# A change to a kernel

A Trainium2 kernel in Tile for eight cores. Each change is traced through the code before it is run; then its result is given, and at the end why.

## The inputs

From the reference program:

~~~python
kernel_name = 'mk_cond_seq_d2_seqx_r2_2882f8'
~~~

The reference program's inputs, by name, type and shape, before any split over the cores:

~~~text
x: bfloat16 [2, 2048, 512]
cond_1024: bfloat16 [2, 512]
L0_cond_w_scale: bfloat16 [512, 512]
L0_cond_w_offset: bfloat16 [512, 512]
L0_cond_wq: bfloat16 [512, 512]
L0_cond_wk: bfloat16 [512, 512]
L0_cond_wv: bfloat16 [512, 512]
L0_cond_wo: bfloat16 [512, 512]
L0_cond_mlp_ln_scale: bfloat16 [512]
L0_cond_w1: bfloat16 [512, 2048]
L0_cond_w2: bfloat16 [2048, 512]
L1_cond_attention_weights: bfloat16 [512, 16]
L1_cond_temperature: bfloat16 [1, 1, 16]
L1_cond_values: bfloat16 [512, 16, 64]
L1_cond_operator: bfloat16 [1024, 512]
L1_cond_ff1: bfloat16 [1024, 512]
L1_cond_ff1_bias: bfloat16 [1, 1, 512]
L1_cond_ff2: bfloat16 [512, 512]
L1_cond_ff2_bias: bfloat16 [1, 1, 512]
L1_cond_ln_gamma: bfloat16 [512]
L1_cond_ln_beta: bfloat16 [512]
~~~

## The kernel

This version passes the check below.

~~~python
import numpy as np
import concourse.bass as bass
from concourse import mybir
dt = mybir.dt
F32, F16, BF16, I32 = dt.float32, dt.float16, dt.bfloat16, dt.int32
AF = mybir.ActivationFunctionType
ALU = mybir.AluOpType
AX = mybir.AxisListType
PSUM = bass.MemoryType.PSUM
GROUPS = [list(range(8))]
ET = mybir.EngineType
DELTA = 70.0
QSCALE = float(1.0 / np.sqrt(512.0))
GELU_C = float(np.sqrt(2.0 / np.pi))
def input_shard_spec():
    b = ("core_a",)
    h = ("core_b", "hbm")
    return {
        "x": (b, None, None),
        "cond_1024": (b, None),
        "L0_cond_wq": (None, h),
        "L0_cond_wk": (None, h),
        "L0_cond_wv": (None, h),
        "L1_cond_operator": (("core_a", "core_b", "hbm"), None),
    }
def _tables():
    f16 = np.float16
    inv = 10000.0 ** (-np.arange(0, 32, 2, dtype=np.float64) / 32)
    pos = (np.arange(4)[:, None, None] * 128 + np.arange(4)[None, :, None] * 512
           + np.arange(128)[None, None, :]).reshape(-1)
    grid = inv[:, None] * pos[None, :].astype(np.float64)
    cos = np.tile(np.repeat(np.cos(grid), 2, axis=0), (4, 1))
    sin = np.tile(np.repeat(np.sin(grid), 2, axis=0), (4, 1))
    cs = np.stack([cos, sin], axis=1).astype(f16)
    ident = np.eye(128, dtype=f16)
    rot = np.zeros((128, 128), f16)
    for i in range(0, 128, 2):
        rot[i + 1, i] = -1.0
        rot[i, i + 1] = 1.0
    tri = np.concatenate([np.triu(np.ones((128, 128))), np.ones((128, 128))], axis=1)
    c16 = np.concatenate([ident, rot, tri], axis=1).astype(f16)
    sel = np.zeros((16, 1024), f16)
    for h in range(16):
        sel[h, 64 * h:64 * h + 64] = 1.0
    percore = np.zeros((8, 128, 20), np.float32)
    for r in range(8):
        percore[r, :, 0:4] = (r % 4) * 512 + 1 + np.arange(4)[None, :] * 128 + np.arange(128)[:, None]
        for s in range(8):
            same = s // 4 == r // 4
            percore[r, :, 4 + s] = 1.0 if same and s < r else 0.0
            percore[r, :, 12 + s] = 0.0 if same else -3.0e38
    pads = np.zeros((2, 32, 4096), f16)
    pads[0, 0] = 1.0
    return cs, c16, sel, percore, pads
class Timeline:
    def __init__(self):
        self.at = {}
    def add(self, base, steps):
        for off, f in steps:
            self.at.setdefault(base + off, []).append(f)
    def run(self, hs):
        for f in self.at.pop(hs, []):
            f()
    def rest(self):
        for hs in sorted(self.at):
            self.run(hs)
def kernel(tc, ins, outs):
    nc = tc.nc
    out = outs[0]
    V, S, G, T, SY = nc.vector, nc.scalar, nc.gpsimd, nc.tensor, nc.sync
    cs_t, c16, sel, percore, pads_t = _tables()
    pads_d = nc.inline_tensor(pads_t, "pads_t")
    cs_d, c16_d = nc.inline_tensor(cs_t, "cs_t"), nc.inline_tensor(c16, "c16_t")
    sel_d, pc_d = nc.inline_tensor(sel, "sel_t"), nc.inline_tensor(percore, "pc_t")
    with (
        tc.sbuf_pool(name="w", bufs=1) as wp,
        tc.sbuf_pool(name="act", bufs=1) as ap,
        tc.sbuf_pool(name="tmp", bufs=2) as tp,
        tc.sbuf_pool(name="pt", bufs=3) as ptp,
        tc.tile_pool(name="ps_s", bufs=2, space=PSUM) as pss,
        tc.tile_pool(name="ps_y", bufs=1, space=PSUM) as psy,
        tc.tile_pool(name="ps_m", bufs=2, space=PSUM) as psm,
    ):
        def mps(dtype=F32):
            return psm.tile([128, 512], dtype, tag="m", name="m_ps")
        order = tc.manual_schedule(engines={ET.PE, ET.Activation, ET.DVE, ET.SP, ET.Pool})
        order.__enter__()
        xr = ins["x"][0].rearrange("(r c p) d -> c p r d", r=4, c=4, p=128)
        xall = ap.tile([128, 4, 4, 512], BF16, name="xall", tag="xt")
        xt = [xall[:, tb] for tb in range(4)]
        SY.dma_start(out=xt[0], in_=xr[0])
        wqkv = wp.tile([128, 4, 384], BF16, name="wqkv", tag="wqkv")
        condT = wp.tile([128, 4], BF16, name="condT")
        wso = wp.tile([128, 8, 512], BF16, name="wso", tag="wso")
        c16s = wp.tile([128, 512], F16, name="c16s")
        css = wp.tile([128, 2, 2048], F16, name="css", tag="cs")
        S.dma_start(out=condT[:], in_=ins["cond_1024"][0].rearrange("(t p) -> p t", p=128))
        S.dma_start(out=c16s[:], in_=c16_d[:])
        SY.dma_start(out=wso[:, 0:4, :], in_=ins["L0_cond_w_scale"].rearrange("(t p) n -> p t n", p=128))
        for i, n in enumerate(("k", "q", "v")):
            S.dma_start(out=wqkv[:, :, 128 * i:128 * i + 128],
                        in_=ins["L0_cond_w" + n].rearrange("(t p) n -> p t n", p=128))
        SY.dma_start(out=wso[:, 4:8, :], in_=ins["L0_cond_w_offset"].rearrange("(t p) n -> p t n", p=128))
        SY.dma_start(out=css[:, :, 0:512], in_=cs_d[:, :, 0:512])
        SY.dma_start(out=xt[1], in_=xr[1])
        for tb in range(2, 4):
            SY.dma_start(out=xt[tb], in_=xr[tb])
        for tb in range(1, 4):
            SY.dma_start(out=css[:, :, 512 * tb:512 * tb + 512], in_=cs_d[:, :, 512 * tb:512 * tb + 512])
        ident, rot, tri = c16s[:, 0:128], c16s[:, 128:256], c16s[:, 256:512]
        def loadw(ap_, shape, name, tag=None, pieces=1):
            t = wp.tile(shape, BF16, name=name, **({"tag": tag} if tag else {}))
            src, n = ap_.rearrange("(t p) n -> p t n", p=128), shape[1] // pieces
            return t, [lambda i=i: G.dma_start(out=t[:, n * i:n * i + n], in_=src[:, n * i:n * i + n])
                       for i in range(pieces)]
        def small_loads():
            d = {}
            steps = []
            for key, src, shape, tag, pieces in (
                    ("wo", ins["L0_cond_wo"], [128, 4, 512], None, 1),
                    ("w1", ins["L0_cond_w1"], [128, 4, 2048], "w1", 4),
                    ("w2", ins["L0_cond_w2"], [128, 16, 512], "w2", 4),
                    ("aw", ins["L1_cond_attention_weights"], [128, 4, 16], None, 1),
                    ("ff2", ins["L1_cond_ff2"], [128, 4, 512], None, 1)):
                d[key], st = loadw(src, shape, key, tag, pieces)
                steps += st
            d["sels"] = wp.tile([16, 1024], F16, name="sels")
            steps.append(lambda: G.dma_start(out=d["sels"][:], in_=sel_d[:]))
            def colvec(ap1, n, name):
                t = wp.tile([128, n], BF16, name=name)
                f = wp.tile([128, n], F32, name=name + "f")
                steps.append(lambda: G.dma_start(out=t[:], in_=ap1.rearrange("(t p) -> p t", p=128)))
                casts.append(lambda: G.tensor_copy(out=f[:], in_=t[:]))
                return f
            casts = []
            d["lnsc"] = colvec(ins["L0_cond_mlp_ln_scale"], 4, "lnsc")
            d["f1b"] = colvec(ins["L1_cond_ff1_bias"][0, 0], 4, "f1b")
            tmpb = wp.tile([128, 16], BF16, name="tmpb")
            steps.append(lambda: G.dma_start(out=tmpb[:], in_=ins["L1_cond_temperature"][0].broadcast_to([128, 16])))
            d["temp"] = tmpb
            rows = wp.tile([128, 3, 512], BF16, name="rows", tag="wqkv")
            def rowvec(ap1, i):
                steps.append(lambda: G.dma_start(
                    out=rows[:, i, :], in_=ap1.rearrange("(o n) -> o n", o=1).broadcast_to([128, 512])))
                return rows[:, i, :]
            d["f2b"] = rowvec(ins["L1_cond_ff2_bias"][0, 0], 0)
            d["gam"] = rowvec(ins["L1_cond_ln_gamma"], 1)
            d["bet"] = rowvec(ins["L1_cond_ln_beta"], 2)
            return d, steps + casts
        def late_loads(d):
            st = []
            def piece(i):
                if i == 0:
                    d["ff1"], a = loadw(ins["L1_cond_ff1"], [128, 8, 512], "ff1", "wso", 2)
                    d["val"], b = loadw(ins["L1_cond_values"].rearrange("d h k -> d (h k)"), [128, 4, 1024], "val",
                                        "cs", 2)
                    st.extend(a + b)
                st[i]()
            return [lambda i=i: piece(i) for i in range(4)]
        def sp_loads(d):
            pid = SY.partition_id()
            d["xo"] = ap.tile([128, 4, 512], BF16, name="xo")
            SY.dma_start(out=d["xo"][:], in_=ins["x"][0, bass.ds((pid % 4) * 512, 512), :]
                         .rearrange("(t p) d -> p t d", p=128))
            d["pcs"] = wp.tile([128, 20], F32, name="pcs")
            SY.dma_start(out=d["pcs"][:], in_=pc_d[bass.ds(pid, 1)].rearrange("a p f -> (a p) f"))
            d["opT"] = wp.tile([128, 4, 128], BF16, name="opT")
            SY.dma_start_transpose(out=d["opT"][:], in_=ins["L1_cond_operator"][:, :])
        gb = (V.partition_id() // 4) * 4
        ones = wp.tile([128, 32], BF16, name="ones")
        V.memset(ones[:], 1.0)
        eps5 = wp.tile([128, 1], F32, name="eps5")
        V.memset(eps5[:], 1e-5)
        eps6 = wp.tile([128, 1], F32, name="eps6")
        V.memset(eps6[:], 1e-6)
        kp = ap.tile([128, 2, 2048], F16, name="kp", tag="kp")
        qpall = ap.tile([128, 4, 2, 512], F16, name="qpall")
        qp = [qpall[:, j] for j in range(4)]
        for i, t in enumerate((kp, qpall)):
            for hh in range(2):
                G.dma_start(out=t[64 * hh + 32:64 * hh + 64].rearrange("p a b -> p (a b)" if i == 0 else "p a b c -> p (a b c)"),
                            in_=pads_d[i])
        ysend = [ap.tile([128, 8, 128], F16, name=f"ysend{j}") for j in range(2)] * 2
        yrecv = [ap.tile([128, 8, 128], F16, name=f"yrecv{j}") for j in range(4)]
        v16 = ap.tile([128, 16, 128], BF16, name="v16")
        def rsqrt_newton(dst, var, n, eps, its=2, V=V):
            v = tp.tile([128, n], F32, name="nw_v")
            i = tp.tile([128, n], I32, name="nw_i")
            a = tp.tile([128, n], F32, name="nw_a")
            nc.vector.tensor_scalar(v[:], var, eps, None, op0=ALU.add)
            nc.vector.tensor_single_scalar(i[:], v[:].bitcast(I32), 1, op=ALU.logical_shift_right)
            nc.vector.tensor_scalar(dst.bitcast(I32), i[:], -1, 1597463007, op0=ALU.mult, op1=ALU.add)
            for _ in range(its):
                V.tensor_tensor(out=a[:], in0=dst, in1=dst, op=ALU.mult)
                V.tensor_tensor(out=a[:], in0=a[:], in1=v[:], op=ALU.mult)
                V.tensor_scalar(a[:], a[:], -0.5, 1.5, op0=ALU.mult, op1=ALU.add)
                V.tensor_tensor(out=dst, in0=dst, in1=a[:], op=ALU.mult)
        D = {}
        xn, xnT = {}, {}
        def ln_dve_stats(tb):
            st = tp.tile([128, 4, 6], F32, name="st")
            mv = tp.tile([128, 4, 2], F32, name="mv")
            rstd = tp.tile([128, 4], F32, name="rstd")
            def stat(t):
                V.bn_stats(out=st[:, t, :], in_=xt[tb][:, t, :])
                V.bn_aggr(out=mv[:, t, :], in_=st[:, t, :])
            def fin():
                rsqrt_newton(rstd[:], mv[:, :, 1], 4, 1e-5)
                xn[tb] = tp.tile([128, 4, 512], F16, name="xn", tag="g4")
            def apply(t):
                V.tensor_scalar(xn[tb][:, t, :], xt[tb][:, t, :], mv[:, t, 0:1], rstd[:, t:t + 1],
                                op0=ALU.subtract, op1=ALU.mult)
            return ([lambda t=t: stat(t) for t in range(4)] + [fin]
                    + [lambda t=t: apply(t) for t in range(4)])
        def ln_early(tb, n_dve):
            st = tp.tile([128, 4, 6], F32, name="st")
            mv = tp.tile([128, 4, 2], F32, name="mv")
            sx = tp.tile([128, 4], F32, name="sx")
            sxx = tp.tile([128, 4], F32, name="sxx")
            m2 = tp.tile([128, 4], F32, name="m2")
            rstd = tp.tile([128, 4], F32, name="rstd")
            nmr = tp.tile([128, 4], F32, name="nmr")
            def stat(t):
                if t < n_dve:
                    V.bn_stats(out=st[:, t, :], in_=xt[tb][:, t, :])
                    V.bn_aggr(out=mv[:, t, :], in_=st[:, t, :])
                    return
                junk = tp.tile([128, 512], BF16, name="junk", tag="h2")
                S.activation(junk[:], xt[tb][:, t, :], AF.Copy, accum_out=sx[:, t:t + 1])
                S.activation(junk[:], xt[tb][:, t, :], AF.Square, accum_out=sxx[:, t:t + 1])
            def fin():
                c = slice(n_dve, 4)
                V.tensor_scalar(mv[:, c, 0], sx[:, c], 1.0 / 512, None, op0=ALU.mult)
                V.tensor_tensor(out=m2[:, c], in0=mv[:, c, 0], in1=mv[:, c, 0], op=ALU.mult)
                V.scalar_tensor_tensor(out=mv[:, c, 1], in0=sxx[:, c], scalar=1.0 / 512, in1=m2[:, c],
                                       op0=ALU.mult, op1=ALU.subtract)
                S.activation(rstd[:], mv[:, :, 1], AF.Sqrt, bias=eps5[:])
                V.reciprocal(out=rstd[:], in_=rstd[:])
                V.scalar_tensor_tensor(out=nmr[:], in0=mv[:, :, 0], scalar=-1.0, in1=rstd[:], op0=ALU.mult, op1=ALU.mult)
                xn[tb] = tp.tile([128, 4, 512], F16, name="xn", tag="g4")
            def apply(t, act):
                if act:
                    S.activation(xn[tb][:, t, :], xt[tb][:, t, :], AF.Identity, scale=rstd[:, t:t + 1],
                                 bias=nmr[:, t:t + 1])
                else:
                    V.tensor_scalar(xn[tb][:, t, :], xt[tb][:, t, :], mv[:, t, 0:1], rstd[:, t:t + 1],
                                    op0=ALU.subtract, op1=ALU.mult)
            return stat, fin, apply
        def xbar(tb):
            xnT[tb] = tp.tile([128, 4, 512], F16, name="xnT")
            for t in range(4):
                SY.dma_start_transpose(out=xnT[tb][:, :, 128 * t:128 * t + 128], in_=xn[tb][:, t, :])
        warm = wp.tile([128, 1], F32, name="warm")
        S.activation(warm[:], eps5[:], AF.Sqrt)
        stat0, fin0, apply0 = ln_early(0, 3)
        stat1, fin1, apply1 = ln_early(1, 0)
        for t in (3, 0, 1, 2):
            stat0(t)
        so_ps = mps()
        so = wp.tile([128, 8], F32, name="so")
        off16 = wp.tile([128, 4, 1], F16, name="off16")
        w16 = wp.tile([128, 4, 384], F16, name="w16")
        ob = wp.tile([128, 2], F32, name="ob")
        obv = wp.tile([128, 128], F32, name="obv")
        def cond_mm(i):
            for m in range(4):
                for k in range(4):
                    T.matmul(so_ps[:, 4 * i + m:4 * i + m + 1], lhsT=wso[:, 4 * i + k, 128 * m:128 * m + 128],
                             rhs=condT[:, k:k + 1], start=(k == 0), stop=(k == 3))
        cond_mm(0)
        fin0()
        for t in range(4):
            apply0(t, t == 3)
        V.tensor_copy(out=so[:, 0:4], in_=so_ps[:, 0:4])
        for k in range(4):
            V.tensor_scalar(w16[:, k, :], wqkv[:, k, :], so[:, k:k + 1], None, op0=ALU.mult)
        xnT[0] = tp.tile([128, 4, 512], F16, name="xnT")
        for d in range(4):
            tps = psy.tile([128, 512], F16, name="t_ps", tag=("z_ps" if d % 2 else "y_ps"))
            for t in range(4):
                T.transpose(tps[:, 128 * t:128 * t + 128], xn[0][:, t, 128 * d:128 * d + 128], ident)
            if d % 2:
                V.tensor_copy(out=xnT[0][:, d, :], in_=tps[:])
            else:
                S.copy(xnT[0][:, d, :], tps[:])
        cond_mm(1)
        V.tensor_copy(out=off16[:, :, 0], in_=so_ps[:, 4:8])
        ob_ps = mps()
        for i in range(2):
            for k in range(4):
                T.matmul(ob_ps[:, 128 + i:129 + i], lhsT=wqkv[:, k, 128 * i:128 * i + 128], rhs=off16[:, k, :],
                         start=(k == 0), stop=(k == 3))
        for k in range(4):
            T.matmul(ob_ps[:, 0:128], lhsT=off16[:, k, :].broadcast_to([128, 128]), rhs=wqkv[:, k, 256:384],
                     start=(k == 0), stop=(k == 3))
        V.tensor_copy(out=ob[:, 0:1], in_=ob_ps[:, 128:129])
        V.tensor_scalar(ob[:, 1:2], ob_ps[:, 129:130], QSCALE, None, op0=ALU.mult)
        V.tensor_copy(out=obv[:], in_=ob_ps[:, 0:128])
        def qkv(tb, early=False):
            blk = slice(512 * tb, 512 * tb + 512)
            raw = {}
            st = []
            def proj(i):
                ps = mps()
                for k in range(4):
                    T.matmul(ps[:], lhsT=w16[:, k, 128 * i:128 * i + 128], rhs=xnT[tb][:, k, :],
                             start=(k == 0), stop=(k == 3))
                raw[i] = tp.tile([128, 512], F16, name="raw", tag="u0")
                if early:
                    S.activation(raw[i][:], ps[:], AF.Identity, scale=QSCALE if i else 1.0, bias=ob[:, i:i + 1])
                else:
                    V.tensor_scalar(raw[i][:], ps[:], QSCALE if i else 1.0, ob[:, i:i + 1], op0=ALU.mult, op1=ALU.add)
            def rope(i):
                ps = mps()
                T.matmul(ps[:], lhsT=rot, rhs=raw[i][:], start=True, stop=True)
                t1 = tp.tile([128, 512], F16, name="t1", tag="u1")
                t2 = tp.tile([128, 512], F16, name="t2", tag="u2")
                (V if early else G).tensor_tensor(out=t1[:], in0=raw[i][:], in1=css[:, 0, blk], op=ALU.mult)
                V.tensor_tensor(out=t2[:], in0=ps[:], in1=css[:, 1, blk], op=ALU.mult)
                raw[i] = tp.tile([128, 512], F16, name="kq", tag="kq")
                V.tensor_tensor(out=raw[i][:], in0=t1[:], in1=t2[:], op=ALU.add)
            def pad(i, h):
                hh, p = h % 2, h // 2
                if i:
                    G.tensor_copy(out=qp[tb][64 * hh:64 * hh + 32, p, :], in_=raw[i][32 * h:32 * h + 32, :])
                else:
                    G.tensor_copy(out=kp[64 * hh:64 * hh + 32, p, blk], in_=raw[i][32 * h:32 * h + 32, :])
            vps = {}
            def vproj(t0):
                if t0 == 0:
                    vps[0] = mps()
                for t in (t0, t0 + 1):
                    for k in range(4):
                        T.matmul(vps[0][:, 128 * t:128 * t + 128], lhsT=xnT[tb][:, k, 128 * t:128 * t + 128],
                                 rhs=w16[:, k, 256:384], start=(k == 0), stop=(k == 3))
            def vout():
                V.tensor_tensor(out=v16[:, 4 * tb:4 * tb + 4, :], in0=vps[0][:].rearrange("p (a b) -> p a b", a=4),
                                in1=obv[:].rearrange("p (o b) -> p o b", o=1).broadcast_to([128, 4, 128]), op=ALU.add)
            def pads(i):
                for h in range(4):
                    if early and h < 3:
                        hh, p = h % 2, h // 2
                        dst = qp[tb][64 * hh:64 * hh + 32, p, :] if i else kp[64 * hh:64 * hh + 32, p, blk]
                        if h == 2 and i:
                            S.copy(dst, raw[i][32 * h:32 * h + 32, :])
                        else:
                            V.tensor_copy(out=dst, in_=raw[i][32 * h:32 * h + 32, :])
                    else:
                        pad(i, h)
            return [(0, lambda: proj(0)), (1, lambda: proj(1)), (2, lambda: rope(0)), (3, lambda: rope(1)),
                    (3, lambda: pads(0)), (4, lambda: vproj(0)), (5, lambda: vproj(2)), (5, vout), (5, lambda: pads(1))
                    ] if not early else [(0, lambda: proj(0)), (0, lambda: proj(1)), (0, lambda: rope(0)),
                                         (0, lambda: pads(0)), (0, lambda: rope(1)), (0, lambda: pads(1)),
                                         (0, lambda: vproj(0)), (0, lambda: vproj(2)), (0, vout)]
        def rowmax(j):
            mx = tp.tile([128, 4, 4], F32, name="mx")
            cn = tp.tile([128, 4, 4], F16, name="cn")
            def one(r, h):
                ps = mps()
                hh, p = h % 2, h // 2
                T.matmul(ps[:], lhsT=qp[j][64 * hh:64 * hh + 64, p, 128 * r:128 * r + 128],
                         rhs=kp[64 * hh:64 * hh + 64, p, 0:512], start=True, stop=True)
                V.reduce_max(mx[:, r, h:h + 1], ps[:], axis=AX.X)
            def fin():
                if j == 0:
                    cz = tp.tile([128, 4, 4, 32], F16, name="cz", tag="x1")
                    G.memset(cz[:], 0.0)
                    V.tensor_scalar(cz[:, :, :, 0], mx[:], -1.0, -DELTA, op0=ALU.mult, op1=ALU.add)
                    ps = mps()
                    for r in range(4):
                        T.matmul(ps[:, 128 * r:128 * r + 128], lhsT=cz[:, r].rearrange("p a b -> p (a b)"), rhs=ident,
                                 start=True, stop=True)
                    for h in range(4):
                        hh, p = h % 2, h // 2
                        (S.copy if p else V.tensor_copy)(qp[0][64 * hh + 32:64 * hh + 33, p, :], ps[32 * h:32 * h + 1, :])
                    return
                V.tensor_scalar(cn[:], mx[:], -1.0, -DELTA, op0=ALU.mult, op1=ALU.add)
                ps = mps()
                for r in range(4):
                    T.matmul(ps[0:4, 128 * r:128 * r + 128], lhsT=cn[:, r, :], rhs=ident, start=True, stop=True)
                crow = tp.tile([4, 512], F16, name="crow", tag="h2T")
                V.tensor_copy(out=crow[:], in_=ps[0:4, :])
                for h in range(4):
                    hh, p = h % 2, h // 2
                    SY.dma_start(out=qp[j][64 * hh + 32:64 * hh + 33, p, :], in_=crow[h:h + 1, :])
            return [lambda r=r, h=h: one(r, h) for h in range(4) for r in range(4)] + [fin]
        for _, f in qkv(0, early=True):
            f()
        for t in range(4):
            stat1(t)
        rm = rowmax(0)
        for f in rm[:8]:
            f()
        fin1()
        for t in range(4):
            apply1(t, True)
        xbar(1)
        for f in rm[8:]:
            f()
        S.activation(warm[:], eps5[:], AF.Exp)
        pts, ysum = {}, {}
        def scores(j, kt, p):
            if p == 0:
                pts[j, kt] = ptp.tile([128, 4, 512], BF16, name="pt")
            ps = pss.tile([128, 1024], F32, tag="s", name="s_ps")
            for hh in range(2):
                T.matmul(ps[:, 512 * hh:512 * hh + 512], lhsT=kp[64 * hh:64 * hh + 64, p, 128 * kt:128 * kt + 128],
                         rhs=qp[j][64 * hh:64 * hh + 64, p, :], start=True, stop=True)
            S.activation(pts[j, kt][:, 2 * p:2 * p + 2, :].rearrange("p a b -> p (a b)"), ps[:], AF.Exp)
        def pv(j, kt, which):
            if kt == 0 and which == 0:
                ysum[j] = (psy.tile([128, 512], F32, name="y_ps"), psy.tile([128, 512], F32, name="z_ps"))
            acc = ysum[j][which]
            for h in range(4):
                T.matmul(acc[32 * h:32 * h + 32, :], lhsT=(ones[:] if which else v16[:, kt, 32 * h:32 * h + 32]),
                         rhs=pts[j, kt][:, h, :], start=(kt == 0), stop=(kt == 15), tile_position=(0, 32 * h))
        st_ = {}
        def norm(j, last=False):
            y_ps, z_ps = ysum[j]
            rs = tp.tile([128, 512], F32, name="rs", tag="rs")
            ys = tp.tile([128, 512], F32, name="ys", tag="rs")
            def take():
                V.tensor_copy(out=rs[:], in_=z_ps[:])
                V.tensor_copy(out=ys[:], in_=y_ps[:])
            def piece(r):
                c = slice(128 * r, 128 * r + 128)
                V.reciprocal(out=rs[:, c], in_=rs[:, c])
            def scale(src):
                V.tensor_tensor(out=ysend[j][:, bass.ds(gb, 4), :], in0=src[:].rearrange("p (a b) -> p a b", a=4),
                                in1=rs[:].rearrange("p (a b) -> p a b", a=4), op=ALU.mult)
            if last:
                V.reciprocal(out=rs[:], in_=z_ps[:])
                scale(y_ps)
                send(j)
                return []
            take()
            return [(r, lambda r=r: piece(r)) for r in range(4)] + [(4, lambda: scale(ys)), (4, lambda: send(j))]
        def send(j):
            inc = cc.remote_dma_broadcast_einops(yrecv[j][:], ysend[j][:], remote_sem=cc.sems[j],
                                                 rearrange="R p S f -> S p R f")
            cc.wait_inc(cc.sems[j], inc, acquire=[yrecv[j][:]])
        x2b = ap.tile([128, 4, 512], BF16, name="x2b")
        x2T = ap.tile([128, 4, 512], BF16, name="x2T")
        att = ap.tile([128, 4, 16], F32, name="att")
        amax = ap.tile([16, 4], F32, name="amax")
        stat = ap.tile([128, 20], F32, name="stat")
        x2f = ap.tile([128, 4, 512], F16, name="x2f")
        def mlp(j, last):
            L = {}
            def s_wo():
                yT = tp.tile([128, 4, 128], F16, name="yT", tag="yT")
                V.tensor_copy(out=yT[:], in_=yrecv[j][:, bass.ds(gb, 4), :])
                ps = mps()
                for g in range(4):
                    T.matmul(ps[:], lhsT=yT[:, g, :], rhs=D["wo"][:, g, :], start=(g == 0), stop=(g == 3))
                L["x1"] = tp.tile([128, 512], F32, name="x1", tag="x1")
                V.tensor_tensor(out=L["x1"][:], in0=ps[:], in1=D["xo"][:, j, :], op=ALU.add)
            def s_ln():
                x1 = L["x1"]
                st2 = tp.tile([128, 6], F32, name="st2")
                mv2 = tp.tile([128, 2], F32, name="mv2")
                V.bn_stats(out=st2[:], in_=x1[:])
                V.bn_aggr(out=mv2[:], in_=st2[:])
                rstd2 = tp.tile([128, 1], F32, name="rstd2")
                if last:
                    S.activation(rstd2[:], mv2[:, 1:2], AF.Sqrt, bias=eps5[:])
                    V.reciprocal(out=rstd2[:], in_=rstd2[:])
                else:
                    rsqrt_newton(rstd2[:], mv2[:, 1:2], 1, 1e-5, V=G)
                L["mv"], L["rstd"] = mv2, rstd2
            def s_h2():
                x1, mv2, rstd2 = L["x1"], L["mv"], L["rstd"]
                L["x1f"] = tp.tile([128, 512], F32, name="x1f", tag="x1f")
                G.tensor_tensor(out=L["x1f"][:], in0=x1[:], in1=D["f2b"], op=ALU.add)
                L["h2"] = tp.tile([128, 512], F16, name="h2", tag="h2")
                V.tensor_scalar(L["h2"][:], x1[:], mv2[:, 0:1], rstd2[:], op0=ALU.subtract, op1=ALU.mult)
            def s_tr():
                tps = mps(F16)
                for d in range(4):
                    T.transpose(tps[:, 128 * d:128 * d + 128], L["h2"][:, 128 * d:128 * d + 128], ident)
                L["h2T"] = tp.tile([128, 4, 128], F16, name="h2T", tag="h2T")
                for d in range(4):
                    V.tensor_scalar(L["h2T"][:, d, :], tps[:, 128 * d:128 * d + 128], D["lnsc"][:, d:d + 1], None,
                                    op0=ALU.mult)
                L["gT"] = tp.tile([128, 16, 128], BF16, name="gT", tag="g4")
                if not last:
                    L["ub"] = tp.tile([128, 2048], F16, name="ub", tag="xnT")
            def s_w1(f4, half):
                if half == 0:
                    L["u"] = mps()
                ps = L["u"]
                for f in (2 * half, 2 * half + 1):
                    for d in range(4):
                        T.matmul(ps[:, 128 * f:128 * f + 128],
                                 lhsT=D["w1"][:, d, 128 * (4 * f4 + f):128 * (4 * f4 + f) + 128],
                                 rhs=L["h2T"][:, d, :], start=(d == 0), stop=(d == 3))
                if half == 0:
                    return
                dst = L["gT"][:, 4 * f4:4 * f4 + 4, :].rearrange("p a b -> p (a b)")
                if last:
                    S.activation(dst, ps[:], AF.Gelu_apprx_tanh)
                    return
                V.tensor_copy(out=L["ub"][:, 512 * f4:512 * f4 + 512], in_=ps[:])
            def s_gelu():
                S.activation(L["gT"][:].rearrange("p a b -> p (a b)"), L["ub"][:], AF.Gelu_apprx_tanh)
            def s_w2(f4):
                if f4 == 0:
                    L["o"] = mps()
                for f in range(4 * f4, 4 * f4 + 4):
                    T.matmul(L["o"][:], lhsT=L["gT"][:, f, :], rhs=D["w2"][:, f, :], start=(f == 0), stop=(f == 15))
            def s_x2():
                V.tensor_tensor(out=x2b[:, j, :], in0=L["o"][:], in1=L["x1"][:], op=ALU.add)
            def s_x2f():
                V.tensor_tensor(out=x2f[:, j, :], in0=L["o"][:], in1=L["x1f"][:], op=ALU.add)
            def s_x2t():
                tps = mps(BF16)
                for d in range(4):
                    T.transpose(tps[:, 128 * d:128 * d + 128], x2b[:, j, 128 * d:128 * d + 128], identb[:])
                V.tensor_copy(out=x2T[:, :, 128 * j:128 * j + 128], in_=tps[:].rearrange("p (a b) -> p a b", a=4))
            def s_cum():
                ps = mps()
                for d in range(4):
                    o = ps[:, 128 * d:128 * d + 128]
                    for i in range(j + 1):
                        T.matmul(o, lhsT=x2b[:, i, 128 * d:128 * d + 128],
                                 rhs=tri[:, 0:128] if i == j else tri[:, 128:256], start=(i == 0), stop=(i == j))
                L["cx"] = tp.tile([128, 4, 128], BF16, name="cx", tag="yT")
                cxf = L["cx"][:].rearrange("p a b -> p (a b)")
                (S.copy if last else V.tensor_copy)(cxf, ps[:])
                if last:
                    V.tensor_copy(out=stat[:, 0:4], in_=ps[:].rearrange("p (a b) -> p a b", a=4)[:, :, 127])
            def s_val(m0):
                ps = mps()
                for m in range(4):
                    for d in range(4):
                        T.matmul(ps[:, 128 * m:128 * m + 128],
                                 lhsT=D["val"][:, d, 128 * (m0 + m):128 * (m0 + m) + 128],
                                 rhs=L["cx"][:, d, :], start=(d == 0), stop=(d == 3))
                dst = cum[m0 // 4][:, :, 128 * j:128 * j + 128]
                src = ps[:].rearrange("p (a b) -> p a b", a=4)
                if last and m0:
                    S.copy(dst, src)
                else:
                    V.tensor_copy(out=dst, in_=src)
            def s_att():
                ps = mps()
                for d in range(4):
                    T.matmul(ps[0:16, 0:128], lhsT=D["aw"][:, d, :], rhs=x2T[:, d, 128 * j:128 * j + 128],
                             start=(d == 0), stop=(d == 3))
                for d in range(4):
                    T.matmul(ps[:, 128:144], lhsT=x2T[:, d, 128 * j:128 * j + 128], rhs=D["aw"][:, d, :],
                             start=(d == 0), stop=(d == 3))
                V.reduce_max(amax[:, j:j + 1], ps[0:16, 0:128], axis=AX.X)
                V.tensor_copy(out=att[:, j, :], in_=ps[:, 128:144])
            def s_stat():
                am = tp.tile([16, 1], F32, name="am")
                V.reduce_max(am[:], amax[:], axis=AX.X)
                am2 = tp.tile([16, 16], F32, name="am2")
                V.tensor_scalar(am2[:], ident[0:16, 0:16], am[:], None, op0=ALU.mult)
                ps = mps()
                T.matmul(ps[:, 0:16], lhsT=ones32[0:16, :], rhs=am2[:], start=True, stop=True)
                V.tensor_copy(out=stat[:, 4:20], in_=ps[:, 0:16])
                inc = cc.remote_dma_broadcast_einops(stats[:], stat[:], remote_sem=cc.sems[4], repeat="R p f -> S p R f")
                cc.wait_inc(cc.sems[4], inc, acquire=[stats[:]])
            def s_w1f(f4):
                s_w1(f4, 0)
                s_w1(f4, 1)
            if last:
                steps = [s_wo, s_ln, s_h2, s_tr] + [lambda f4=f4: s_w1f(f4) for f4 in range(4)]
                steps += [lambda: S.activation(warm[:], eps5[:], AF.Exp)]
                steps += [lambda f4=f4: s_w2(f4) for f4 in range(4)]
                return steps + [s_x2, s_x2t, s_cum, s_att, s_stat, s_x2f, lambda: s_val(0), lambda: s_val(4)]
            if j == 2:
                off = (0, 1, 4, 5, 7, 8, 9, 10, 12, 14, 15, 16, 17, 18, 18, 19, 19, 20, 21, 21)
            else:
                off = (0, 1, 5, 6, 8, 10, 12, 14, 16, 18, 20, 22, 24, 26, 26, 27, 28, 29, 30, 31)
            steps = [s_wo, s_ln, s_h2, s_tr] + [lambda f4=f4: s_w1f(f4) for f4 in range(4)] + [s_gelu]
            steps += [lambda f4=f4: s_w2(f4) for f4 in range(4)]
            steps += [s_x2, s_x2f, s_x2t, s_cum, lambda: s_val(0), lambda: s_val(4), s_att]
            return list(zip(off, steps))
        identb = wp.tile([128, 128], BF16, name="identb")
        G.tensor_copy(out=identb[:], in_=ident)
        cumt = ap.tile([128, 8, 512], F32, name="cumt", tag="xt")
        cum = [cumt[:, 0:4], cumt[:, 4:8]]
        for j in range(2):
            G.memset(ysend[j][:], 0.0)
        stats = ap.tile([128, 8, 20], F32, name="stats")
        ones32 = wp.tile([16, 128], F32, name="ones32")
        V.memset(ones32[:], 1.0)
        wof = ap.tile([128, 8, 512], BF16, name="wof")
        wofm = tp.tile([128, 512], BF16, name="wofm", tag="u0")
        f1c = wp.tile([128, 4], F32, name="f1c")
        def fuse_w(part):
            ps = mps()
            if part == 0:
                for k in range(4):
                    T.matmul(ps[:], lhsT=D["opT"][:, k, :], rhs=D["ff1"][:, 4 + k, :], start=(k == 0), stop=(k == 3))
                V.tensor_copy(out=wofm[:], in_=ps[:])
            else:
                for m in range(4):
                    for k in range(4):
                        T.matmul(ps[:, m:m + 1], lhsT=D["ff1"][:, 4 + k, 128 * m:128 * m + 128],
                                 rhs=condT[:, k:k + 1], start=(k == 0), stop=(k == 3))
                V.tensor_tensor(out=f1c[:], in0=ps[:, 0:4], in1=D["f1b"][:], op=ALU.add)
        line = Timeline()
        line.add(0, qkv(1))
        l2, l3 = ln_dve_stats(2), ln_dve_stats(3)
        line.add(0, [(i // 2, f) for i, f in enumerate(l2)] + [(4, lambda: xbar(2))])
        line.add(5, [(i // 2, f) for i, f in enumerate(l3)] + [(4, lambda: xbar(3))])
        line.add(8, qkv(2))
        line.add(15, qkv(3))
        line.add(10, [(i, f) for i, f in enumerate(rowmax(1))])
        def open_coll():
            st_["coll"] = tc.collective(replica_groups=GROUPS, sems=6,
                                        shared_outs=[y[:] for y in yrecv] + [stats[:], wof[:]])
            return st_["coll"].__enter__()
        def fuse_send():
            fuse_w(0)
            inc = cc.remote_dma_broadcast_einops(wof[:], wofm[:], remote_sem=cc.sems[5], repeat="R p f -> S p R f")
            cc.wait_inc(cc.sems[5], inc, acquire=[wof[:]])
            fuse_w(1)
        line.add(10, [(0, lambda: sp_loads(D))])
        dl, steps = small_loads()
        D.update(dl)
        line.add(4, list(enumerate(steps)))
        line.add(25, list(enumerate(late_loads(D))))
        for hs in range(128):
            j, kt, p = hs // 32, (hs % 32) // 2, hs % 2
            if hs == 30:
                cc = open_coll()
            if hs == 44:
                fuse_send()
            scores(j, kt, p)
            if hs >= 3 and p == 1:
                n = (hs - 3) // 2
                pv(n // 16, n % 16, 0)
                pv(n // 16, n % 16, 1)
            if hs >= 32 and hs % 32 == 1:
                line.add(hs + 1, norm(j - 1))
                line.add(hs + (11 if j < 3 else 9), mlp(j - 1, False))
                if j < 3:
                    line.add(hs + 2, [(i + i // 2, f) for i, f in enumerate(rowmax(j + 1))])
            line.run(hs)
        for which in range(2):
            pv(3, 15, which)
        norm(3, True)
        line.rest()
        for f in mlp(3, True):
            f()
        st_["coll"].__exit__(None, None, None)
        fps = [pss.tile([128, 1024], F32, tag="s", name="f_ps") for _ in range(2)]
        fm = [fps[m // 2][:, 512 * (m % 2):512 * (m % 2) + 512] for m in range(4)]
        for m in range(4):
            for k in range(4):
                T.matmul(fm[m], lhsT=D["ff1"][:, k, 128 * m:128 * m + 128], rhs=x2T[:, k, :], start=(k == 0), stop=False)
        pcs = D["pcs"]
        gm8 = tp.tile([128, 8, 16], F32, name="gm8")
        V.tensor_tensor(out=gm8[:], in0=stats[:, :, 4:20],
                        in1=pcs[:, 12:20].rearrange("p (r o) -> p r o", o=1).broadcast_to([128, 8, 16]), op=ALU.add)
        gm = tp.tile([128, 16], F32, name="gm")
        V.reduce_max(gm[:], gm8[:].rearrange("p r h -> p h r"), axis=AX.X)
        def rowb(t2d):
            return t2d.rearrange("p (o h) -> p o h", o=1).broadcast_to([128, 4, 16])
        e = tp.tile([128, 4, 16], F32, name="e")
        V.tensor_tensor(out=e[:], in0=att[:], in1=rowb(gm[:]), op=ALU.subtract)
        V.tensor_tensor(out=e[:], in0=e[:], in1=rowb(D["temp"][:]), op=ALU.mult)
        S.activation(e[:], e[:], AF.Exp)
        pm = tp.tile([128, 4, 8], F32, name="pm")
        V.tensor_tensor(out=pm[:], in0=stats[:, :, 0:4].rearrange("p r d -> p d r"),
                        in1=pcs[:, 4:12].rearrange("p (o r) -> p o r", o=1).broadcast_to([128, 4, 8]), op=ALU.mult)
        pref = tp.tile([128, 4], F32, name="pref")
        V.reduce_sum(pref[:], pm[:], axis=AX.X)
        pp = tp.tile([128, 4, 2], BF16, name="pp")
        V.tensor_copy(out=pp[:, :, 0], in_=pref[:])
        V.tensor_tensor(out=pp[:, :, 1], in0=pref[:], in1=pp[:, :, 0], op=ALU.subtract)
        pv_ps = mps()
        for m in range(8):
            for d in range(4):
                T.matmul(pv_ps[:, 2 * m:2 * m + 2], lhsT=D["val"][:, d, 128 * m:128 * m + 128], rhs=pp[:, d, :],
                         start=(d == 0), stop=(d == 3))
        den = tp.tile([128, 4, 16], F32, name="den")
        V.tensor_tensor(out=den[:], in0=e[:], in1=pcs[:, 0:4].rearrange("p (t o) -> p t o", o=1).broadcast_to([128, 4, 16]),
                        op=ALU.mult)
        V.tensor_scalar(den[:], den[:], 1e-30, None, op0=ALU.add)
        V.reciprocal(out=den[:], in_=den[:])
        rat = tp.tile([128, 4, 16], BF16, name="rat")
        V.tensor_tensor(out=rat[:], in0=e[:], in1=den[:], op=ALU.mult)
        rt_ps = mps(BF16)
        for t in range(4):
            T.transpose(rt_ps[0:16, 128 * t:128 * t + 128], rat[:, t, :], identb[:])
        ratT = tp.tile([16, 512], BF16, name="ratT", tag="u0")
        V.tensor_copy(out=ratT[:], in_=rt_ps[0:16, :])
        pcol = tp.tile([128, 8], F32, name="pcol")
        V.reduce_sum(pcol[:], pv_ps[:, 0:16].rearrange("p (m o) -> p m o", o=2), axis=AX.X)
        ao = wp.tile([128, 8, 512], BF16, name="ao", tag="cs")
        rps = {}
        def ratio_b(m):
            rps[m] = mps()
            T.matmul(rps[m][:], lhsT=D["sels"][:, 128 * m:128 * m + 128], rhs=ratT[:], start=True, stop=True)
            V.scalar_tensor_tensor(out=ao[:, m, :], in0=cum[m // 4][:, m % 4, :], scalar=pcol[:, m:m + 1], in1=rps[m][:],
                                   op0=ALU.add, op1=ALU.mult)
        ratio_b(0)
        ratio_b(1)
        for k in range(8):
            if k < 6:
                ratio_b(k + 2)
            for m in range(4):
                T.matmul(fm[m], lhsT=wof[:, k, 128 * m:128 * m + 128], rhs=ao[:, k, :], start=False, stop=(k == 7))
        rT = ap.tile([128, 4, 512], BF16, name="rT", tag="kp")
        for m in range(4):
            if m % 2:
                V.tensor_scalar(rT[:, m, :], fm[m], f1c[:, m:m + 1], 0.0, op0=ALU.add, op1=ALU.max)
            else:
                S.activation(rT[:, m, :], fm[m], AF.Relu, bias=f1c[:, m:m + 1])
        ov = out.rearrange("b (r t p) d -> p (b r) t d", r=4, t=4, p=128)
        fall2 = [wp.tile([128, 2, 8, 512], BF16, name=f"fall{i}", tag=f"w{i + 1}") for i in range(2)]
        falls = [fall2[t // 2][:, t % 2] for t in range(4)]
        with tc.collective(replica_groups=GROUPS, sems=4, shared_outs=[f[:] for f in fall2]) as c2:
            Z = {}
            def stage_a(t):
                ps = (psy.tile([128, 512], F32, name="o_ps", tag=("y_ps" if t % 2 else "z_ps")) if t < 2 else mps())
                for k in range(4):
                    T.matmul(ps[:], lhsT=rT[:, k, 128 * t:128 * t + 128], rhs=D["ff2"][:, k, :], start=(k == 0), stop=False)
                T.matmul(ps[:], lhsT=ident, rhs=x2f[:, t, :], start=False, stop=True)
                st3 = tp.tile([128, 6], F32, name="st3")
                mv3 = tp.tile([128, 2], F32, name="mv3")
                rstd3 = tp.tile([128, 1], F32, name="rstd3")
                V.bn_stats(out=st3[:], in_=ps[:])
                V.bn_aggr(out=mv3[:], in_=st3[:])
                S.activation(rstd3[:], mv3[:, 1:2], AF.Sqrt, bias=eps6[:])
                Z[t] = ps, mv3, rstd3
            def stage_b(t):
                ps, mv3, rstd3 = Z[t]
                nmr3 = tp.tile([128, 1], F32, name="nmr3")
                V.reciprocal(out=rstd3[:], in_=rstd3[:])
                V.scalar_tensor_tensor(out=nmr3[:], in0=mv3[:, 0:1], scalar=-1.0, in1=rstd3[:], op0=ALU.mult, op1=ALU.mult)
                xh = tp.tile([128, 512], F16, name="xh", tag="u2")
                S.activation(xh[:], ps[:], AF.Identity, scale=rstd3[:], bias=nmr3[:])
                Z[t] = xh
            def stage_c(t):
                xh = Z[t]
                V.tensor_tensor(out=xh[:], in0=xh[:], in1=D["gam"], op=ALU.mult)
                fin = tp.tile([128, 512], BF16, name="fin", tag="u1")
                V.tensor_tensor(out=fin[:], in0=xh[:], in1=D["bet"], op=ALU.add)
                inc = c2.remote_dma_broadcast_einops(falls[t], fin[:], remote_sem=c2.sems[t], repeat="R p f -> S p R f")
                c2.wait_inc(c2.sems[t], inc, acquire=[falls[t]])
            S.activation(warm[:], eps5[:], AF.Sqrt)
            stage_a(0)
            stage_a(1)
            stage_b(0)
            stage_a(2)
            stage_b(1)
            stage_c(0)
            stage_a(3)
            stage_b(2)
            stage_c(1)
            stage_b(3)
            stage_c(2)
            stage_c(3)
            for t in range(4):
                SY.dma_start(out=ov[:, 0:4, t, :], in_=falls[t][:, 0:4, :])
                S.dma_start(out=ov[:, 4:8, t, :], in_=falls[t][:, 4:8, :])
        order.__exit__(None, None, None)
~~~

## The check

Each version is built for the chip and then run in the instruction-level simulator with its race detector on. The run must end, and the outputs must be finite and agree with the reference within bounds. A version can fail by a data race, a semaphore race, a deadlock, NaN or inf, wrong values, a read of memory that it has not written, or a refusal by the build. The simulator fills memory that was never written with NaN and refuses most reads of bytes that still belong to an earlier tile. Tile gives a tile its slot at its first write; tiles of one tag take their slots in the order in which the code first writes them, while other ready work may be reordered; a deadlock over slots is found when the kernel is built.

## Change 1, to the kernel above

~~~diff
--- before.py
+++ after.py
@@ -10,6 +10,7 @@
 GROUPS = [list(range(8))]
 ET = mybir.EngineType
 DELTA = 70.0
+SUM_LIMIT = 1e32
 QSCALE = float(1.0 / np.sqrt(512.0))
 GELU_C = float(np.sqrt(2.0 / np.pi))
 def input_shard_spec():
@@ -415,13 +416,70 @@
                 T.matmul(acc[32 * h:32 * h + 32, :], lhsT=(ones[:] if which else v16[:, kt, 32 * h:32 * h + 32]),
                          rhs=pts[j, kt][:, h, :], start=(kt == 0), stop=(kt == 15), tile_position=(0, 32 * h))
         st_ = {}
+        def true_max_block(j):
+            mxa = tp.tile([128, 4, 4, 4], F32, name="mxa")
+            mxt = tp.tile([128, 4, 4], F32, name="mxt")
+            cz = tp.tile([128, 4, 4, 32], F16, name="czf", tag="x1")
+            for h in range(4):
+                hh, p = h % 2, h // 2
+                V.memset(qp[j][64 * hh + 32:64 * hh + 33, p, :], 0.0)
+            for h in range(4):
+                hh, p = h % 2, h // 2
+                for r in range(4):
+                    for c in range(4):
+                        ps = mps()
+                        T.matmul(ps[:], lhsT=qp[j][64 * hh:64 * hh + 64, p, 128 * r:128 * r + 128],
+                                 rhs=kp[64 * hh:64 * hh + 64, p, 512 * c:512 * c + 512], start=True, stop=True)
+                        V.reduce_max(mxa[:, r, h, c:c + 1], ps[:], axis=AX.X)
+            V.reduce_max(mxt[:].rearrange("p a b -> p (a b)"), mxa[:].rearrange("p a b c -> p (a b) c"), axis=AX.X)
+            V.memset(cz[:], 0.0)
+            V.tensor_scalar(cz[:, :, :, 0], mxt[:], -1.0, None, op0=ALU.mult)
+            ps = mps()
+            for r in range(4):
+                T.matmul(ps[:, 128 * r:128 * r + 128], lhsT=cz[:, r].rearrange("p a b -> p (a b)"), rhs=ident,
+                         start=True, stop=True)
+            for h in range(4):
+                hh, p = h % 2, h // 2
+                V.tensor_copy(out=qp[j][64 * hh + 32:64 * hh + 33, p, :], in_=ps[32 * h:32 * h + 1, :])
+            acc = pss.tile([128, 1024], F32, tag="s", name="acc_ps")
+            for kt in range(16):
+                pt = ptp.tile([128, 4, 512], BF16, name="pt")
+                for p in range(2):
+                    for hh in range(2):
+                        ps = mps()
+                        T.matmul(ps[:], lhsT=kp[64 * hh:64 * hh + 64, p, 128 * kt:128 * kt + 128],
+                                 rhs=qp[j][64 * hh:64 * hh + 64, p, :], start=True, stop=True)
+                        S.activation(pt[:, 2 * p + hh, :], ps[:], AF.Exp)
+                for which in range(2):
+                    for h in range(4):
+                        T.matmul(acc[32 * h:32 * h + 32, 512 * which:512 * which + 512],
+                                 lhsT=(ones[:] if which else v16[:, kt, 32 * h:32 * h + 32]),
+                                 rhs=pt[:, h, :], start=(kt == 0), stop=(kt == 15), tile_position=(0, 32 * h))
+            rf = tp.tile([128, 512], F32, name="rf", tag="x1f")
+            V.reciprocal(out=rf[:], in_=acc[:, 512:1024])
+            V.tensor_tensor(out=ysend[j][:, bass.ds(gb, 4), :], in0=acc[:, 0:512].rearrange("p (a b) -> p a b", a=4),
+                            in1=rf[:].rearrange("p (a b) -> p a b", a=4), op=ALU.mult)
         def norm(j, last=False):
             y_ps, z_ps = ysum[j]
             rs = tp.tile([128, 512], F32, name="rs", tag="rs")
             ys = tp.tile([128, 512], F32, name="ys", tag="rs")
+            bad = tp.tile([1, 1], I32, name="bad")
+            def range_check(src):
+                sm = tp.tile([128, 1], F32, name="sm")
+                okb = tp.tile([128, 1], BF16, name="okb")
+                V.reduce_max(sm[:], src[:], axis=AX.X)
+                V.tensor_scalar(okb[:], sm[:], SUM_LIMIT, None, op0=ALU.is_le)
+                ps = mps()
+                T.matmul(ps[0:1, 0:1], lhsT=okb[:], rhs=ones[:, 0:1], start=True, stop=True)
+                V.tensor_scalar(bad[:], ps[0:1, 0:1], 127.5, None, op0=ALU.is_lt)
+            def redo_if_bad():
+                fl = nc.values_load(bad[0:1, 0:1], engines=[ET.PE, ET.Activation, ET.DVE], min_val=0, max_val=1)
+                with tc.If(fl > 0):
+                    true_max_block(j)
             def take():
                 V.tensor_copy(out=rs[:], in_=z_ps[:])
                 V.tensor_copy(out=ys[:], in_=y_ps[:])
+                range_check(rs)
             def piece(r):
                 c = slice(128 * r, 128 * r + 128)
                 V.reciprocal(out=rs[:, c], in_=rs[:, c])
@@ -429,12 +487,15 @@
                 V.tensor_tensor(out=ysend[j][:, bass.ds(gb, 4), :], in0=src[:].rearrange("p (a b) -> p a b", a=4),
                                 in1=rs[:].rearrange("p (a b) -> p a b", a=4), op=ALU.mult)
             if last:
+                range_check(z_ps)
                 V.reciprocal(out=rs[:], in_=z_ps[:])
                 scale(y_ps)
+                redo_if_bad()
                 send(j)
                 return []
             take()
-            return [(r, lambda r=r: piece(r)) for r in range(4)] + [(4, lambda: scale(ys)), (4, lambda: send(j))]
+            return [(r, lambda r=r: piece(r)) for r in range(4)] + [(4, lambda: scale(ys)), (4, redo_if_bad),
+                                                                    (4, lambda: send(j))]
         def send(j):
             inc = cc.remote_dma_broadcast_einops(yrecv[j][:], ysend[j][:], remote_sem=cc.sems[j],
                                                  rearrange="R p S f -> S p R f")
~~~

### Trace

1. Diff, in order.
   - `SUM_LIMIT = 1e32` is a Python constant.
   - `true_max_block(j)` adds tiles `mxa`, `mxt`, `czf` (tag `x1`), `acc` (tag `s`, two banks), sixteen `pt` (pool `pt`, 3 slots), `rf` (tag `x1f`) and many `m` tiles. It writes pad rows of `qp[j]` and four blocks of `ysend[j]`.
   - `norm` gains `bad` [1,1] I32, `range_check` (`sm`, `okb`, one `m` tile) and `redo_if_bad` (register load plus `tc.If`).
   - `take()` calls `range_check(rs)`; the `last` path calls `range_check(z_ps)` and `redo_if_bad()`; the list gains `(4, redo_if_bad)` between `scale` and `send`.

2. Does `range_check` read written bytes? In `take()`, `rs` is filled by `V.tensor_copy(out=rs[:], in_=z_ps[:])` first, and `piece(0)` overwrites `rs` only later on the same engine, with Tile tracking that write after read. For j=3, `z_ps` is complete after `pv(3, 15, 1)`, whose four quadrants h=0..3 cover all 128 partitions. `sm`, `okb` and `bad` are each written whole before being read. This closes.

3. What value does the check give? `okb` is 1.0 per partition when the maximum is at most 1e32. The matmul has lhsT [128,1] and rhs `ones[:, 0:1]`, both bf16, with K=128, so `ps[0:1, 0:1]` = 128. Then `128 < 127.5` gives 0 and `bad` = 0. If any partition fails, the sum is at most 127 and `bad` = 1. A sum near the limit would need a score about 140 above the maximum of its first 512 keys, because `-DELTA` shifts by 70 and exp(74) is about 1e32. The original kernel's finite result makes this improbable for the drawn inputs, so the branch is expected to be skipped. The direction of the test is correct.

4. Are the operands legal? `reduce_max` on the vector engine reads SBUF or PSUM along the free axis. `bad` goes to SBUF from one PSUM input. The body uses only `V`, `T` and `S`; `gb` comes from `V.partition_id()`. Register engines are `[ET.PE, ET.Activation, ET.DVE]`, which match the body exactly. No GpSimd access to PSUM appears. The pad memsets start at partitions 32 and 96. `scale(y_ps)` and the rerun each have one PSUM input beside an SBUF input. This closes on the printed operands.

5. When does each conditional run? `line.add(hs + 1, norm(j - 1))` at hs=33, 65 and 97 gives bases 34, 66 and 98, so the redo runs at 38, 70 and 102. The last runs after the loop.

6. Suspicion: the `pt` pool has three slots and the body allocates sixteen. At hs=38 `scores(1, 3, 0)` has run, and `pv` at hs=37 used n=17. Tiles n=18 (full, unread) and n=19 (half written) are alive across the block; one slot is free. The body's first `pt` takes it, its own eight pv matmuls read it, and the next needs a slot. Under strict rotation the next would claim n=18, whose reader stands after the block, and the build would find a cycle. Is allocation rotating? The original code answers: in `mlp(3, True)`, `L["o"]` holds one of two `m` slots from `s_w2(0)` to `s_x2f`, while `s_x2t`, `s_cum`, `s_att` and `s_stat` each take another. Rotation would hand the second of these the slot of `L["o"]` before `s_x2f` reads it. Slots therefore come from whichever is free. One slot circulates through sixteen trips; hs=70 and 102 have the same phase (kt=3, p=0).

7. Are two `m` slots enough for the body? At 38, `mlp(0)` has not begun (base 44). At 70, `mlp(0)` has `s_w2(0)` at 62 and both `s_x2` and `s_x2f` at offset 26, hs=70. Those entries were added at hs=33, and `norm(1)` at hs=65, so the Timeline list runs `s_x2`, `s_x2f`, then `scale`, redo and send. `L["o"]` is finished before the block. At 102, `mlp(1)` (base 76, offset 26) falls at 102 too, added at 65 before `norm(2)` at 97. After the loop, `mlp(2)` started at 106 and ended at 127. In the body, each `ps` is consumed before the second next one needs its slot.

8. Tags `x1` and `x1f`: `L["x1"]` and `L["x1f"]` have their last readers in those same `s_x2` and `s_x2f` entries, ahead of the block; `cz` of `rowmax(0)` is long finished. Each tag has two slots and the body takes one. Tag `s`: `acc` takes one of two, and no other `s` tile opens inside. No cycle.

9. PSUM banks: 4 for `s`, 2 for `psy`, 2 for `m`, unchanged at 8. In `acc`, y lies in columns 0 to 511 and z in 512 to 1023, separate banks; the four h groups use separate quadrants. The Trainium skill's PSUM page limits a `first_mm` clear to bank × quadrant, so no open group loses its bits.

10. Data hazards around the branch: `scale` writes `ysend[j]`, the body may rewrite it, and `send(j)` follows in order. `ysend[0]` and `ysend[2]` share storage, but the send of j=0 was already an accessor tracked in the original. `qp[j]` has its last ordinary reader at `scores(j, 15, 1)`, before the block. Pad rows 33 to 63 of `qp` remain zero, and row 32 of `kp` is one, so the new -max enters the scores.

11. Space: new tags add mxa 512, mxt 128, and 64 each for `bad`, `sm` and `okb`, 832 bytes in all at two buffers. The growth is small.

12. Can the branch hang? The loads on the three engines follow one producer of `bad`, and the PE matmul of `range_check` precedes them. No core waits for a peer inside the block. How the conditional balances its semaphores inside an open collective and a manual schedule is not printed.

13. Weighing: no fault follows from the printed lines. The riskiest new access is the body's reuse of `pt` and `m` slots in mid-stream; it closes through free-slot allocation and through `s_x2`/`s_x2f` preceding redo in the Timeline list. Some doubt remains over the builder's treatment of the conditional. The forecast is a pass.

Verdict before the run: it passes the check (chance of passing: 66 in 100).

### Result

The version deadlocked.

~~~text
concourse.bass_interp.DeadlockException: Deadlock detected!
Tile pt_1367 (needed by I-1154, BassTileConditionalBlock from kernel.py::477) is waiting for a slot of tag 'pt' (without tag= or offset=, a tile's tag is its name) of pool 'pt' (bufs=3); only 2 of that tag's slots are held (by pt_1114, pt_1136), but this control-flow block can't start until as many are free as its body uses.
If the tiles on a line above must be live at the same time, raise bufs= for their tag or give some of them another tag.
Core 0, ins I-1706, InstRemoteDMABroadcastHostgenTriggerAnt from kernel.py::500 deadlocked waiting for instruction I-1705, InstTensorTensor from kernel.py::460 to complete in instruction I-1706
Core 0, ins I-1707, InstRemoteWaitInc from kernel.py::502 deadlocked waiting for instruction I-1706, InstRemoteDMABroadcastHostgenTriggerAnt from kernel.py::500 to complete in instruction I-1707
Core 0, ins I-1709, InstMatmult from kernel.py::362 deadlocked waiting for instruction I-1154, BassTileConditionalBlock from kernel.py::477 to start in instruction I-1709
Core 0, ins I-1709, InstMatmult from kernel.py::362 deadlocked waiting for instruction I-1693, InstMatmult from kernel.py::450 to start in instruction I-1709
Core 0, ins I-1710, InstTensorReduce from kernel.py::364 deadlocked waiting for instruction I-1709, InstMatmult from kernel.py::362 to complete in instruction I-1710
Core 0, ins I-1710, InstTensorReduce from kernel.py::364 deadlocked waiting for instruction I-1693, InstMatmult from kernel.py::450 to start in instruction I-1710
Core 0, ins I-1710, InstTensorReduce from kernel.py::364 deadlocked waiting for instruction I-1154, BassTileConditionalBlock from kernel.py::477 to start in instruction I-1710
Core 0, ins I-1712, InstMatmult from kernel.py::408 deadlocked waiting for instruction I-1380, InstMatmult from kernel.py::455 to start in instruction I-1712
[cut]
~~~

## Trying a fix

The message's block at line 477 is `with tc.If(fl > 0)`; pt_1367 is the body's `pt`, pool `pt` has 3 slots and pt_1114 and pt_1136 hold 2. For `norm(0)`, `redo_if_bad` runs at hs=38. `scores(1, 3, 0)` has half filled pts[1, 3], and pts[1, 2] awaits its `pv` at hs=39, so both stay live across the block. One slot is free. Step 6 let it circulate, but a block reserves its body's whole use before starting, and `ptp.tile` inside `for kt in range(16)` makes sixteen tiles that may spread over several slots. The repair here caps the body's use at one: one tile made before the loop. A fourth buffer would cost 4096 bytes per partition without capping it. hs=70 and 102 are mended too; tags `m`, `s`, `x1`, `x1f` have enough free.

~~~diff
--- before.py
+++ after.py
@@ -443,6 +443,6 @@
                 V.tensor_copy(out=qp[j][64 * hh + 32:64 * hh + 33, p, :], in_=ps[32 * h:32 * h + 1, :])
             acc = pss.tile([128, 1024], F32, tag="s", name="acc_ps")
+            pt = ptp.tile([128, 4, 512], BF16, name="pt")
             for kt in range(16):
-                pt = ptp.tile([128, 4, 512], BF16, name="pt")
                 for p in range(2):
                     for hh in range(2):
~~~

The body now needs one `pt` slot and one is free at hs=38, 70 and 102; after the loop all three are. Each `kt` rewrites all four slices after the eight matmuls of the previous trip, which stand earlier in program order, so no cycle arises inside. No byte is added. The body also needs up to two `m` slots, both free once `s_x2f` has run. The remaining risk is the conditional's handling within the open collective, hidden so far by this deadlock. Chance of passing: 77 in 100.

The patched version passed the check.

The pass confirms that `pt` alone stopped the block: the body's `mps()` tiles on tag `m` stayed and did not. The patch cures the fault. Inside the redo, each trip's exps must now wait for the previous trip's `pv` matmuls. The redo's values are likely untested, the branch being expected to be skipped; the patched version was not run on a chip.

## Why change 1 failed

The deciding rule is the message's own: a control-flow block cannot start until as many slots of a tag are free as its body uses. A slot that the body would free on its way does not let the block start. The use is capped at the tag's slots: the patched body makes far more `m` tiles than that pool's two slots, and its block still starts. Before the change no block stood between `scores` and the `pv` calls that trail it, so each `pt` slot was claimed by itself, when the oldest tile had been read.

On a chip. The build stops while the instructions are being ordered, so no program exists and nothing reaches a chip.

The trace in hindsight. Step 6 went wrong at its close, "One slot circulates through sixteen trips". That assumes slots are granted one by one inside the block as they fall free. The supporting argument, that `L["o"]` survives in `mlp(3, True)`, concerns straight-line code; it answers whether slots rotate and says nothing about a `tc.If` body, whose slots must be free before it starts.

Step 7 asks the same question, "Are two `m` slots enough for the body", about turnover inside it. Its useful part is the check that `L["o"]` is finished beforehand. The patched version kept the body's `mps()` calls and passed, so tag `m` did not block the start.

Step 12 looked for a hang in the flag, the peers and the semaphores, not in slots. Step 13 repeats the error of step 6 when it says that the reuse of `pt` and `m` slots "closes through free-slot allocation". Its remaining doubt, over the builder's treatment of the conditional, lay close to the fault but was not turned into a count of free slots at the start.

To carry over. When a conditional block is inserted between the writes and reads of a pipelined tag, count the slots its body uses of that tag against those free at its start. In a tag of several slots, tiles that the body makes one after another do not count as one slot: here sixteen `pt` tiles could not start on the one free slot, and one tile made before the loop could.
